# A change to a kernel

A Trainium2 kernel in raw Bass. Each change is traced through the code before it is run; then its result is given, and at the end why.

## The inputs

From the reference program:

~~~python
kernel_name = 'mk_early_fusion_d1_tok_img768_r4_0e612b'
~~~

The reference program's inputs, by name, type and shape:

~~~text
x: float32 [32, 3, 224, 224]
txt: float32 [32, 77, 192]
L0_tok_W: float32 [192, 3, 16, 16]
L0_tok_b: float32 [192]
L0_attn_dw_w: float32 [192, 1, 9]
L0_attn_pw_w: float32 [12, 16, 16]
L0_attn_pw_b: float32 [192]
L0_attn_ak_w: float32 [12, 9, 16]
L0_attn_ak_b: float32 [108]
L0_attn_pt_w: float32 [192, 192]
L0_attn_pt_b: float32 [192]
L0_ffn_Wg: float32 [192, 8]
L0_ffn_W1: float32 [8, 192, 1024]
L0_ffn_W2: float32 [8, 512, 192]
~~~

## The kernel

This version passes the check below. Parts that the changes do not touch are left out, as marked.

~~~python
import numpy as np
import concourse.bass as bass
from concourse import mybir
from contextlib import ExitStack
B, CIN, IMG, PATCH = 32, 3, 224, 16
GRID = IMG // PATCH
CURVE = 16
TI, TT, D = CURVE * CURVE, 77, 192
L = TI + TT
KC = CIN * PATCH * PATCH // 128
H, IPG, K = 12, 16, 9
PAD = (K - 1) // 2
D2 = D - 128
HA = 128 // IPG
HB = H - HA
E, TOPK, HID = 8, 2, 512
CAP = int(1.2 * B * L / E)
SLOT_TILE, CHUNK = 640, 128
# ... lines 19 to 27 left out
CT = [128, 128, TT]
ROW = 2 * D + H * K
SEG, R = 16, 21
LROWS = SEG * R + 2 * PAD
GIMG = 128 // SEG
NG = B // GIMG
RL = L - (SEG - 1) * R
SL = 7
NSL = R // SL
BIG = 1e30
NIT = NG + 1
# ... lines 39 to 45 stand in the diff
    rows = nc.dram_tensor("token_rows", (B, LROWS, ROW), fp32, kind="Internal").ap()
    xslots = nc.dram_tensor("expert_inputs", (NS, XW), u16, kind="Internal").ap()
    def wait(eng, sem, value):
        if isinstance(value, int) and value <= 0:
            return
        eng.wait_ge(sem, value)
# ... lines 52 to 54 left out
    with top:
# ... lines 56 to 59 left out
        sb, _, sem = allocator(top)
# ... lines 61 to 63 left out
        with st:
            sb, pb, sem = allocator(st)
            idn = sb("identity", [128, 128])
# ... lines 67 to 84 left out
            mv = sb("mean_var", [128, 6, 2])
            rs = sb("rstd", [128, 2, 6])
            tmp6 = sb("tmp6", [128, 2, 6])
# ... lines 88 to 95 stand in the diff
            kmax = sb("kmax", [128, R * H])
            ksum = sb("ksum", [128, R * H])
            krec = sb("krec", [128, R * H])
            prod = [sb(f"prod{n}", [128, SL * D]) for n in range(2)]
            xrow = sb("slot_rows", [128, R, XW], u16)
            xrow16 = xrow[:, :, :].bitcast(fp16)
            stats2 = sb("stats2", [128, R, 6])
# ... lines 103 to 111 stand in the diff
            lg, lg2, eq = sb("lg", [128, R, E]), sb("lg2", [128, R, E]), sb("eq", [128, R, E])
            m12, i12 = sb("m12", [128, TOPK, R]), sb("i12", [128, TOPK, R])
            oh = sb("onehot", [128, TOPK * E, R])
            ohv = sb("onehot_valid", [128, TOPK * E, R])
# ... lines 116 to 123 left out
            bankT = [pb(f"bankT{c}") for c in range(2)]
            bankK = [pb(f"bankK{c}") for c in range(2)]
            bankV = pb("bankV")
            bankN = pb("bankN")
# ... lines 128 to 130 left out
            fill_done = sem("fill_done")
            x_loaded = [sem(f"x_loaded{u}") for u in range(2)]
            txt_loaded = [sem(f"txt_loaded{u}") for u in range(2)]
            row_stored = [sem(f"row_stored{u}") for u in range(2)]
            conv_w_ready = sem("conv_w_ready")
            h_ready = sem("h_ready")
# ... lines 137 to 140 left out
            pool_step2 = sem("pool_step2")
# ... lines 142 to 145 left out
            key_ready = sem("key_ready")
            ca_done = sem("ca_done")
            v_ready = sem("v_ready")
# ... lines 149 to 161 stand in the diff
            h_stored = sem("h_stored")
            block = st.enter_context(nc.Block())
# ... lines 164 to 176 stand in the diff
            def turns_of(eng, body, peel):
                for it in range(peel):
                    body(it)
                with eng.Fori(peel, NIT - 1) as it:
                    body(it)
                body(NIT - 1)
            def last_pair(it, q):
                return first(it, NG - 1) and q == PPI - 1
            @block.sync
            def _(sp):
                def load_x(j, u):
                    sp.dma_start(xb[u][:, :, :], x[bass.ds(4 * j + 2 * u, 2), :, :].rearrange("b p f -> p b f"))\
                      .then_inc(x_loaded[u], 16)
                def load_txt(j, u):
                    wait(sp, row_stored[u], 64 * j)
# ... lines 192 to 194 left out
                def store(j, u):
                    p = 2 * j + u
                    sp.wait_ge(v_evac, 3 * p + 3)
                    sp.wait_ge(kern_evac, 3 * p + 3)
                    for m in range(2):
                        img = rows[bass.ds(2 * p + m, 1), :, :]
                        sp.dma_start(img[:, PAD:PAD + TI, :].rearrange("b (c p) f -> p (b c) f", p=128),
# ... lines 202 to 237 stand in the diff
                load_x(0, 1)
# ... lines 239 to 266 stand in the diff
                    nc.gpsimd.memset(cst[:, k, :], c).then_inc(cst_set, 1)
                pool.wait_ge(zeroed, 1)
                for v in range(2):
# ... lines 270 to 273 left out
                def layer_norm(mean, var, tmp, res, n, sem_, at):
                    TTn = nc.gpsimd.tensor_tensor
                    TTn(tmp[:, 0, :], var, cst[:, 1, 0:n], ALU.add).then_inc(sem_, 1)
                    pool.wait_ge(sem_, at + 1)
                    TTn(res[:, 0, :], tmp[:, 0, :], cst[:, 0, 0:n], ALU.pow).then_inc(sem_, 1)
                    pool.wait_ge(sem_, at + 2)
                    TTn(tmp[:, 1, :], mean, res[:, 0, :], ALU.mult).then_inc(sem_, 1)
                    pool.wait_ge(sem_, at + 3)
                    TTn(res[:, 1, :], tmp[:, 1, :], cst[:, 2, 0:n], ALU.mult).then_inc(sem_, 1)
                def pair_norm(p):
# ... lines 284 to 300 stand in the diff
                        nc.gpsimd.indirect_dma_start(
                            out=xslots[:, :], out_offset=bass.IndirectOffsetOnAxis(ap=idx[:, k, r:r + 1], axis=0),
                            in_=xrow[:, r, :], in_offset=None, bounds_check=NS - 1, oob_is_err=False)\
                            .then_inc(scattered, 16)
                    if part == 2:
                        pool.wait_ge(scattered, 16 * NSC * (g + 1))
# ... lines 307 to 319 stand in the diff
                    body(it)
                body(NG - 1)
                body(NIT - 1)
# ... lines 323 to 325 left out
            def _(act):
                act.wait_ge(zeroed, 1)
                act.dma_start(rows[:, 0:PAD, :], zeros[0:B, :].unsqueeze(1).to_broadcast([B, PAD, ROW]))\
                   .then_inc(fill_done, 16)
                tail = LROWS - PAD - L
                act.dma_start(rows[:, PAD + L:LROWS, :], zeros[0:B, :].unsqueeze(1).to_broadcast([B, tail, ROW]))\
                   .then_inc(fill_done, 16)
                act.dma_start(out[N:N + 2 * SLOT_TILE, :].rearrange("(p j) d -> p j d", p=CHUNK),
                              zeros[0:CHUNK, 0:D].unsqueeze(1).to_broadcast([CHUNK, 2 * SLOT_TILE // CHUNK, D]))\
                   .then_inc(fill_done, 16)
                act.wait_ge(empty_set, 2)
                tiles = xslots.rearrange("(e t p j) f -> e p t (j f)", t=TPE, p=CHUNK, e=E)
                for e in range(E):
                    for v in range(2):
                        act.dma_start(tiles[e][:, v::2, :], empty[v][:, :, :].rearrange("p j f -> p (j f)").unsqueeze(1)
                                      .to_broadcast([CHUNK, (TPE + 1 - v) // 2, SLOT_TILE // CHUNK * XW]))\
                           .then_inc(fill_done, 16)
                def normalise(p, u):
                    act.wait_ge(pool_step, NPOOL * (p + 1))
                    wait(act, tq_ready, 3 * p - 3)
                    for c in (0, 1, 2):
                        for m in range(2):
                            parts = [(0, 0, D)] if m == 0 else [(2 * 128, 0, 128), (D, 128, D2)]
                            for to, ch, n in parts:
                                last = nc.scalar.activation(
                                    qn[u][:, c, to:to + n], rowb[u][:, c, m, D + ch:D + ch + n], ACT.Identity,
                                    bias=rs[:, 1, 2 * c + m:2 * c + m + 1], scale=rs[:, 0, 2 * c + m:2 * c + m + 1])
                    last.then_inc(qn_ready, 1)
                def tiles_out(p, u):
                    for t in range(3):
                        act.wait_ge(tq_ready, 3 * p + t + 1)
                        if t == 0:
                            wait(act, ca_done, 3 * p - 3)
                        nc.scalar.copy(qT[u][:, t, PAD:PAD + L], bankT[(u + t) % 2][:, 0:L]).then_inc(qT_done, 1)
                def scores_out(p, j, u):
                    for c in range(3):
                        act.wait_ge(kern_ready, 3 * p + c + 1)
                        if c == 0:
                            wait(act, row_stored[u], 64 * j)
                        T = CT[c]
                        nc.scalar.copy(rowb[u][0:T, c, :, 2 * D:2 * D + HA * K],
                                       bankN[0:T, 0:2 * HA * K].rearrange("p (m k) -> p m k", m=2))
# ... lines 368 to 394 stand in the diff
                        if q == 3 and groups:
# ... lines 396 to 408 stand in the diff
                    body(it)
                body(NG - 1)
                body(NIT - 1)
            @block.vector
            def _(dve):
# ... lines 414 to 422 left out
                V.memset(zeros[:, :], 0.0).then_inc(zeroed, 1)
                dve.wait_ge(const_loaded, NCONST)
                V.tensor_copy(idn16[:, :], idn[:, :])
                for t in range(2):
                    for k in range(K):
                        last = V.tensor_scalar(conv_w[:, t, k, :], pw_sb[:, t, :], dw_sb[:, t, k:k + 1], None, ALU.mult)
                last.then_inc(conv_w_ready, 1)
                def norm(p, j, u):
                    wait(dve, row_stored[u], 64 * j)
                    for c in range(2):
                        dve.wait_ge(h_ready, 2 * p + c + 1)
# ... lines 434 to 439 left out
                    for c in (2, 0, 1):
                        for m in range(2):
                            last = V.bn_stats(stats[:, 2 * c + m, :], rowb[u][:, c, m, D:2 * D])
                    last.then_inc(stats_done, 1)
                    dve.wait_ge(stats_done, p + 1)
                    wait(dve, pool_step, NPOOL * p)
                    settled(dve)
                    for n in range(6):
                        last = V.bn_aggr(mv[:, n, :], stats[:, n, :])
                    last.then_inc(aggr_done, 1)
                def attend(p, u, t):
                    dve.wait_ge(key_ready, 3 * p + t + 1)
                    wait(dve, kern_ready, 3 * p - 3)
# ... lines 453 to 455 left out
                    T = CT[t]
# ... lines 457 to 466 left out
                    return counted[0]
                def after(g, k):
# ... lines 469 to 475 stand in the diff
                    a = done(V.tensor_reduce(kmax[:, :], kb[:, :, :], AX.X, ALU.max))
                    after(g, a)
                    V.tensor_tensor(kb[:, :, :], kb[:, :, :], kmax[:, :].unsqueeze(2).to_broadcast([128, R * H, K]),
                                    ALU.subtract).then_inc(sc_ready, 1)
                def softmax_end(g):
                    dve.wait_ge(sc_exp, g + 1)
                    a = done(V.tensor_reduce(ksum[:, :], kb[:, :, :], AX.X, ALU.add))
                    after(g, a)
                    a = done(V.reciprocal(krec[:, :], ksum[:, :]))
                    after(g, a)
                    a = done(V.tensor_tensor(kb[:, :, :], kb[:, :, :],
                                             krec[:, :].unsqueeze(2).to_broadcast([128, R * H, K]), ALU.mult))
                    after(g, a)
                def window(g, s):
                    acc = hg[:, SL * s:SL * (s + 1), :].rearrange("p a d -> p (a d)")
                    made, added = {}, {}
                    def mult(k):
                        if k >= 2:
                            after(g, added[k - 2])
                        made[k] = done(V.tensor_tensor(
                            prod[k % 2][:, :].rearrange("p (a d) -> p a d", d=IPG),
                            vx[:, (SL * s + k) * D:(SL * s + k + SL) * D].rearrange("p (a d) -> p a d", d=IPG),
                            kb[:, SL * s * H:SL * (s + 1) * H, k:k + 1].to_broadcast([128, SL * H, IPG]), ALU.mult))
                    def add(k):
# ... lines 500 to 520 stand in the diff
                    dve.wait_ge(lg_ready, g + 1)
                    a = done(V.tensor_copy(lg[:, :, :], bankN[:, 0:R * E].rearrange("p (r e) -> p r e", e=E)))
                    revv = rev[:, :].rearrange("p (r e) -> p r e", e=E)
# ... lines 524 to 545 left out
                    V.tensor_tensor(gap[:, :], m12[:, 1, :], m12[:, 0, :], ALU.subtract).then_inc(gap_ready, 1)
# ... lines 547 to 553 left out
                def places(g):
# ... lines 555 to 566 left out
                    dve.sem_inc(pre_read, 1)
# ... lines 568 to 588 left out
                    wait(dve, rows_sent, g)
# ... lines 590 to 594 left out
                    a = done(V.tensor_scalar(tid[:, :], tid[:, :], float(GIMG * L), None, ALU.add))
                norm(0, 0, 0)
# ... lines 597 to 621 stand in the diff
                    body(it)
                with dve.Fori(2, NIT - 2) as it:
# ... lines 624 to 627 left out
            def _(pe):
                T_ = nc.tensor
                def patch(p, j, u):
                    pe.wait_ge(x_loaded[u], 16 * (j + 1))
                    for c in range(2):
                        wait(pe, h_in_rows, 2 * p + c - 1)
                        for m in range(2):
                            for kc in range(KC):
                                mm = T_.matmul(bankH[c][:, m * D:(m + 1) * D],
                                               xb[u][:, m, kc * TI + c * 128:kc * TI + c * 128 + 128],
                                               wp_sb[:, kc, :], start=(kc == 0), stop=(kc == KC - 1))
                        mm.then_inc(h_ready, 1)
                def transposes(p, u):
                    pe.wait_ge(qn_ready, p + 1)
                    for t in range(3):
                        wait(pe, qT_done, 3 * p + t - 1)
                        for c in range(3):
                            T = CT[c]
                            mm = T_.transpose(bankT[(u + t) % 2][:, c * 128:c * 128 + T],
                                              qn[u][0:T, c, TILE_AT[t]:TILE_AT[t] + 128], idn[0:T, 0:T])
                        mm.then_inc(tq_ready, 1)
                def conv(p, u, t):
                    pe.wait_ge(qT_done, 3 * p + t + 1)
                    wait(pe, ca_done, 3 * p + t - 1)
                    for k in range(K):
                        mm = T_.matmul(bankK[(u + t) % 2][:, 0:L], conv_w[:, t // 2, k, :],
                                       qT[u][:, t, k:k + L], start=(k == 0), stop=(k == K - 1))
                    mm.then_inc(key_ready, 1)
                def values(p, u, c):
                    pe.wait_ge(qT_done, 3 * p + 3)
                    wait(pe, v_evac, 3 * p + c)
                    T, lo = CT[c], PAD + 128 * c
                    T_.matmul(bankV[0:T, 0:D], qT[u][:, 0, lo:lo + T], ptA_sb[:, :], start=True, stop=False)
                    T_.matmul(bankV[0:T, D:2 * D], qT[u][:, 1, lo:lo + T], ptA_sb[:, :], start=False, stop=False)
                    T_.matmul(bankV[0:T, 0:2 * D], qT[u][:, 2, lo:lo + T], ptB_sb[:, :], start=False, stop=True)\
                      .then_inc(v_ready, 1)
                def scores(p, u, c):
                    pe.wait_ge(ca_done, 3 * p + 3)
                    wait(pe, kern_evac, 3 * p + c)
                    T, n = CT[c], HA * K
                    for t in range(3):
                        mm = T_.matmul(bankN[0:T, t * n:(t + 1) * n], ca[u][:, t, 128 * c:128 * c + T],
# ... lines 670 to 696 stand in the diff
                    pe.wait_ge(v_evac, 3 * p + c)
                    T_.matmul(bankV[:, 0:16], low_sb[:, :], cnt[:, :], start=True, stop=True)
                    T_.matmul(bankV[:, 16:32], ones[:, 0:128], cnt[:, :], start=True, stop=True).then_inc(pre_ready, 1)
# ... lines 700 to 705 stand in the diff
                        logits(it - 1, 2 * NPAIR // 2 - 1)
                        counts_before(it - 1, NPAIR, 0)
# ... lines 708 to 728 stand in the diff
                for it in range(2):
                    body(it)
                with pe.Fori(2, NIT - 2) as it:
# ... lines 732 to 735 left out
        with st:
            sb, pb, sem = allocator(st)
            NJ, NCH = HID // 128, SLOT_TILE // CHUNK
# ... lines 739 to 743 left out
            NMETA = 5
# ... lines 745 to 781 left out
            def _(sp):
                def load_w(e):
                    for dst, src in ((wstage[:, 0:F1], W1[bass.ds(e, 1), 0:128, :].rearrange("e p f -> p (e f)")),
# ... lines 785 to 788 left out
                        sp.dma_start(dst, src).then_inc(w_loaded, 16)
                def body(i):
                    for t in range(BODY):
                        n, ee = BODY * i + t, t // TPE
                        wait(sp, xt_ready, n - 1)
                        wait(sp, meta_done, n - 1)
                        sp.dma_start(xin[t % 2][:, :, :], xslots[bass.ds(n * SLOT_TILE, SLOT_TILE), :]
                                     .rearrange("(p j) f -> p j f", j=NCH)).then_inc(xin_loaded[t % 2], 16)
                        if t % TPE == 1 and not (is_last(i) and ee == 1):
                            e = 2 * i + ee + 1
                            wait(sp, w_high, e)
                            wait(sp, w_low, e)
# ... lines 801 to 804 left out
            def _(pool):
                def body(i):
                    for t in range(BODY):
                        n, v = BODY * i + t, t % 2
                        pool.wait_ge(y_evac, NG2 * (n + 1))
                        if t % TPE == 0:
                            for v2 in range(2):
                                wait(pool, added[v2], adds(v2, i, t))
# ... lines 813 to 821 left out
            def _(act):
# ... lines 823 to 859 left out
            def _(dve):
# ... lines 861 to 881 left out
                def body(i):
                    for t in range(BODY):
# ... lines 884 to 889 left out
                        for lo, hi, k in parts:
                            last = V.tensor_scalar(wsl[t % NMETA][lo:hi, :],
# ... lines 892 to 921 left out
            def _(pe):
                T_ = nc.tensor
                def tr(i, t):
# ... lines 925 to 928 left out
                    for c in range(NCH):
                        for at, ch in ((0, 0), (SLOT_TILE, 128), (2 * SLOT_TILE, LOA)):
                            b, col = divmod(at + c * CHUNK, BX)
                            mm = T_.transpose(bankX[b][:, col:col + CHUNK], xin[v][:, c, ch:ch + 128].bitcast(fp16),
                                              idn16[:, :])
                    mm.then_inc(xt_ready, 1)
                def up(i, t):
# ... lines 936 to 941 left out
                    for j in range(NJ):
                        for m in range(2):
                            high, both, low = (xT[v][:, q * SLOT_TILE + m * HALF:q * SLOT_TILE + (m + 1) * HALF] for q in range(3))
                            for half, bank, ready, free in ((1, bankG, gate_ready, silu_done), (0, bankU, up_ready, prod_done)):
                                wait(pe, free, NU * n + 2 * j + m - 1)
                                lo = half * HID + j * 128
# ... lines 948 to 954 left out
                def down(i, t):
                    n, v, ee = BODY * i + t, t % 2, t // TPE
                    pe.wait_ge(lo_done, NJ * n + NJ)
                    for b in range(NG2):
                        wait(pe, y_evac, NG2 * n + b - 1)
                        for c in range(2 * b, min(2 * b + 2, NCH)):
                            cs = slice(c * CHUNK, (c + 1) * CHUNK)
                            o = bankY[(NG2 * t + b) % 2][:, (c % 2) * D:(c % 2 + 1) * D]
                            for j in range(NJ):
# ... lines 964 to 966 left out
                                mm = T_.matmul(o, hl[v][:, j, cs], wh[ee][:, ws], start=False, stop=(j == NJ - 1))
                        mm.then_inc(y_ready, 1)
# ... lines 969 to 994 left out
def _layout(a):
# ... lines 996 to 1013 left out
    ptt = np.asarray(a["L0_attn_pt_w"]).T
    ptBl = np.zeros((128, 2 * D), f)
    ptBl[:D2, :D] = ptt[128:]
# ... lines 1017 to 1022 stand in the diff
    slotbase = np.broadcast_to(np.array([e * CAPE + k * CAPK - 1 for k in range(TOPK) for e in range(E)]), (128, 16))
# ... lines 1024 to 1030 stand in the diff
    }
def kernel(**inputs):
    import concourse.bacc as _bacc
# ... lines 1034 to 1044 left out
~~~

## The check

Each version is built for the chip and then run in the instruction-level simulator with its race detector on. The run must end, and the outputs must be finite and agree with the reference within bounds. A version can fail by a data race, a semaphore race, a deadlock, NaN or inf, wrong values, a read of memory that it has not written, or a refusal by the build. The simulator fills memory that was never written with NaN and refuses most reads of bytes that still belong to an earlier tile.

## Change 1, to the kernel above

~~~diff
--- before.py
+++ after.py
@@ -39,7 +39,7 @@
 LOB, LOA, META = D, D + D2, 2 * D
 XW = META + 8
 WSCALE = 64.0
-def build(nc, x, txt, wpatch, tokb, dw, pw, pwb, akA, akB, akb, ptA, ptB, ptb, wg, W1, W2,
+def build(nc, x, txt, wpatch, tokb, dw, pw, pwb, akA, akB, akb, ptA, ptB, ptb, wg, wgpair, W1, W2,
           ident, lower, revrank, valid, slotbase, tokid, out):
     fp32, fp16, i32, u16 = mybir.dt.float32, mybir.dt.float16, mybir.dt.int32, mybir.dt.uint16
     ALU, ACT, AX = mybir.AluOpType, mybir.ActivationFunctionType, mybir.AxisListType
@@ -88,8 +88,7 @@
             cst = sb("pool_constants", [128, 3, R])
             zeros = sb("zeros", [128, ROW])
             empty = [sb(f"empty_slots{v}", [CHUNK, SLOT_TILE // CHUNK, XW], u16) for v in range(2)]
-            vx = sb("values_or_normed", [128, (R + 2 * PAD) * D])
-            xn = vx[:, 0:R * D].rearrange("p (r d) -> p r d", d=D)
+            vx = sb("window_values", [128, (R + 2 * PAD) * D])
             kb = sb("kb", [128, R * H, K])
             hg = sb("hidden_group", [128, R, D])
             akb_sb = sb("akb_sb", [128, H * K])
@@ -103,9 +102,8 @@
             mv2 = sb("mean_var2", [128, R, 2])
             rs2 = sb("rstd2", [128, 2, R])
             tmp21 = sb("tmp21", [128, 2, R])
-            xTa = [sb(f"xTa{n}", [128, 3 * 128]) for n in range(2)]
-            xTb = [sb(f"xTb{n}", [D2, 3 * 128]) for n in range(2)]
-            wgA, wgB = sb("wgA", [128, E]), sb("wgB", [D2, E])
+            xTr = [sb(f"xTr{n}", [128, 3 * 128]) for n in range(2)]
+            wgA, wgP = sb("wgA", [128, E]), sb("wgP", [128, 2 * E])
             low_sb, ones = sb("lower_sb", [128, 128]), sb("ones", [128, TOPK * E * R])
             rev, val, tid = sb("rev", [128, R * E]), sb("val", [128, R]), sb("token_numbers", [128, R])
             sbase = sb("sbase", [128, TOPK * E])
@@ -149,13 +147,15 @@
             v_evac = sem("v_evac")
             kern_ready = sem("kern_ready")
             kern_evac = sem("kern_evac")
-            g_loaded = sem("g_loaded")
+            vk_loaded = sem("vk_loaded")
+            hg_loaded = sem("hg_loaded")
             step = sem("vector_step")
             sc_ready, sc_exp = sem("sc_ready"), sem("sc_exp")
             window_done = sem("window_done")
             aggr2_done = sem("aggr2_done")
             xn_ready, xh_ready, xl_ready = sem("xn_ready"), sem("xh_ready"), sem("xl_ready")
             tr_ready, tr_evac, lg_ready, lg_read = sem("tr_ready"), sem("tr_evac"), sem("lg_ready"), sem("lg_read")
+            routed = sem("routed")
             gap_ready, ex_ready = sem("gap_ready"), sem("ex_ready")
             cnt_ready, pre_ready, pre_read = sem("cnt_ready"), sem("pre_ready"), sem("pre_read")
             idx_ready, scattered, rows_sent = sem("idx_ready"), sem("scattered"), sem("rows_sent")
@@ -164,13 +164,16 @@
             CONSTS = [(idn[:, :], ident), (wp_sb[:, :, :], wpatch), (tokb_sb[:, :], tokb), (dw_sb[:, :, :], dw),
                       (pw_sb[:, :, :], pw), (pwb_sb[:, :], pwb), (akA_sb[:, :], akA), (akB_sb[:, :], akB),
                       (ptA_sb[:, :], ptA), (ptB_sb[:, :], ptB), (ptb_sb[:, :], ptb),
-                      (akb_sb[:, :], akb), (wgA[:, :], wg[0:128, :]), (wgB[:, :], wg[128:D, :]), (low_sb[:, :], lower),
+                      (akb_sb[:, :], akb), (wgA[:, :], wg[0:128, :]), (wgP[:, :], wgpair), (low_sb[:, :], lower),
                       (rev[:, :], revrank), (val[:, :], valid), (sbase[:, :], slotbase), (tid[:, :], tokid)]
             NCONST = 16 * len(CONSTS)
             NFILL = 3 + 2 * E
             NPOOL = 4
-            NQ = R // 3
+            PAIRS = [min(2 * n, R - 2) for n in range(-(-R // 2))]
+            NQ = len(PAIRS)
+            GI3 = 2 * (GIMG // 2 - 1)
             NSC = TOPK * R
+            NHS = NSL * GIMG + GIMG
             PPI = GIMG // 2
             def first(it, n=0):
                 return isinstance(it, int) and it == n
@@ -202,36 +205,42 @@
                                      rowb[u][:, 0:2, m, :]).then_inc(row_stored[u], 16)
                         sp.dma_start(img[:, PAD + TI:PAD + L, :].rearrange("b p f -> p (b f)"),
                                      rowb[u][0:TT, 2, m, :]).then_inc(row_stored[u], 16)
-                def load_group(g):
-                    for u in range(2):
-                        sp.wait_ge(row_stored[u], 64 * (2 * g + 2))
-                    wait(sp, tr_ready, NQ * g)
-                    wait(sp, xh_ready, g)
-                    wait(sp, xl_ready, g)
-                    wait(sp, h_stored, 16 * 2 * GIMG * g)
-                    for m in range(GIMG):
+                def load_vk(g, lo, hi):
+                    sp.wait_ge(row_stored[0], 64 * (2 * g + 2 if hi > 4 else 2 * g + 1))
+                    sp.wait_ge(row_stored[1], 64 * (2 * g + 2 if hi > 6 else 2 * g + 1))
+                    wait(sp, window_done, NSL * g)
+                    for m in range(lo, hi):
                         seg = rows[bass.ds(g * GIMG + m, 1), :, :]
                         ps = slice(m * SEG, (m + 1) * SEG)
                         body = seg[:, PAD:PAD + SEG * R, :].rearrange("b (s r) f -> (b s) r f", r=R)
+                        sp.dma_start(kb[ps, :, :].rearrange("p (r h) k -> p r (h k)", h=H),
+                                     body[:, :, 2 * D:ROW]).then_inc(vk_loaded, 16)
                         sp.dma_start(vx[ps, 0:R * D].rearrange("p (r d) -> p r d", d=D),
                                      seg[:, 0:SEG * R, 0:D].rearrange("b (s r) f -> (b s) r f", r=R))\
-                          .then_inc(g_loaded, 16)
+                          .then_inc(vk_loaded, 16)
                         sp.dma_start(vx[ps, R * D:(R + 2 * PAD) * D].rearrange("p (r d) -> p r d", d=D),
                                      seg[:, 2 * PAD:2 * PAD + SEG * R, 0:D]
                                      .rearrange("b (s r) f -> (b s) r f", r=R)[:, R - 2 * PAD:R, :])\
-                          .then_inc(g_loaded, 16)
-                        sp.dma_start(hg[ps, :, :], body[:, :, D:2 * D]).then_inc(g_loaded, 16)
-                        sp.dma_start(kb[ps, :, :].rearrange("p (r h) k -> p r (h k)", h=H),
-                                     body[:, :, 2 * D:ROW]).then_inc(g_loaded, 16)
-                def store_group(g):
-                    sp.wait_ge(window_done, g + 1)
+                          .then_inc(vk_loaded, 16)
+                def load_hidden(g):
+                    wait(sp, tr_ready, NQ * g)
+                    wait(sp, xh_ready, NSL * g)
+                    wait(sp, xl_ready, NSL * g)
+                    for m in range(GIMG):
+                        seg = rows[bass.ds(g * GIMG + m, 1), :, :]
+                        sp.dma_start(hg[m * SEG:(m + 1) * SEG, :, :],
+                                     seg[:, PAD:PAD + SEG * R, D:2 * D].rearrange("b (s r) f -> (b s) r f", r=R))\
+                          .then_inc(hg_loaded, 16)
+                def store_slice(g, s):
+                    sp.wait_ge(window_done, NSL * g + s + 1)
                     full = (SEG - 1) * R
                     for m in range(GIMG):
                         dst = out[bass.ds((g * GIMG + m) * L, L), :]
-                        sp.dma_start(dst[0:full, :].rearrange("(s r) d -> s r d", r=R),
-                                     hg[m * SEG:(m + 1) * SEG - 1, :, :]).then_inc(h_stored, 16)
-                        sp.dma_start(dst[full:L, :].rearrange("(s r) d -> s r d", r=RL),
-                                     hg[(m + 1) * SEG - 1:(m + 1) * SEG, 0:RL, :]).then_inc(h_stored, 16)
+                        sp.dma_start(dst[0:full, :].rearrange("(s r) d -> s r d", r=R)[:, s * SL:(s + 1) * SL, :],
+                                     hg[m * SEG:(m + 1) * SEG - 1, s * SL:(s + 1) * SL, :]).then_inc(h_stored, 16)
+                        n = min((s + 1) * SL, RL) - s * SL
+                        sp.dma_start(dst[full + s * SL:full + s * SL + n, :].unsqueeze(0),
+                                     hg[(m + 1) * SEG - 1:(m + 1) * SEG, s * SL:s * SL + n, :]).then_inc(h_stored, 16)
                 load_x(0, 0)
                 for dst, src in CONSTS:
                     sp.dma_start(dst, src).then_inc(const_loaded, 16)
@@ -239,28 +248,39 @@
                 sp.wait_ge(zeroed, 1)
                 for u in range(2):
                     load_txt(0, u)
+                sp.wait_ge(h_ready, 2)
+                load_x(1, 0)
                 def body(it):
-                    if not first(it):
-                        if first(it, 1):
-                            sp.wait_ge(fill_done, 16 * NFILL)
-                        load_group(it - 1)
+                    pairs, groups = not first(it, NIT - 1), not first(it)
                     for q in range(PPI):
-                        if not first(it, NIT - 1):
+                        if pairs:
                             j, u = 2 * it + q // 2, q % 2
+                            if not (first(it, NG - 1) and q >= 1):
+                                sp.wait_ge(h_ready, 2 * (PPI * it + q + 1) + 2)
+                                load_x(j + 1 + u, 1 - u)
+                            if q == 3:
+                                if first(it):
+                                    sp.wait_ge(fill_done, 16 * NFILL)
+                                load_vk(it, 0, GI3)
+                        if groups and q == 1:
+                            store_slice(it - 1, 0)
+                        if pairs:
                             store(j, u)
                             if not (first(it, NG - 1) and q >= 2):
-                                sp.wait_ge(h_ready, 2 * (2 * j + u) + 2)
-                                load_x(j + 1, u)
                                 load_txt(j + 1, u)
-                        if q == 2 and not first(it):
-                            store_group(it - 1)
+                        if groups and q == 1:
+                            store_slice(it - 1, 1)
+                        if groups and q == 2:
+                            store_slice(it - 1, 2)
+                    if pairs:
+                        load_vk(it, GI3, GIMG)
+                        load_hidden(it)
                 for it in range(2):
                     body(it)
                 with sp.Fori(2, NIT - 2) as it:
                     body(it)
                 body(NG - 1)
                 body(NIT - 1)
-                sp.wait_ge(h_stored, 16 * 2 * B)
             @block.gpsimd
             def _(pool):
                 for k, c in enumerate((-0.5, EPS, -1.0)):
@@ -284,17 +304,21 @@
                     pool.wait_ge(aggr_done, p + 1)
                     wait(pool, qn_ready, p)
                     layer_norm(mv[:, :, 0], mv[:, :, 1], tmp6, rs, 6, pool_step, NPOOL * p)
-                def group_norm(g):
-                    pool.wait_ge(aggr2_done, g + 1)
-                    layer_norm(mv2[:, :, 0], mv2[:, :, 1], tmp21, rs2, R, pool_step2, NPOOL * g)
-                    pool.wait_ge(xh_ready, g + 1)
-                    nc.gpsimd.tensor_tensor(xrow16[:, :, LOB:LOA], xn[:, :, 128:D], xrow16[:, :, 128:D], ALU.subtract)
-                    nc.gpsimd.tensor_tensor(xrow16[:, :, LOA:META], xn[:, :, 0:128], xrow16[:, :, 0:128], ALU.subtract)\
+                def group_norm(g, s):
+                    ss = slice(s * SL, (s + 1) * SL)
+                    pool.wait_ge(aggr2_done, NSL * g + s + 1)
+                    layer_norm(mv2[:, ss, 0], mv2[:, ss, 1], tmp21[:, :, ss], rs2[:, :, ss], SL, pool_step2,
+                               NPOOL * (NSL * g + s))
+                def low_parts(g, s):
+                    ss = slice(s * SL, (s + 1) * SL)
+                    pool.wait_ge(xh_ready, NSL * g + s + 1)
+                    nc.gpsimd.tensor_tensor(xrow16[:, ss, LOB:LOA], hg[:, ss, 128:D], xrow16[:, ss, 128:D], ALU.subtract)
+                    nc.gpsimd.tensor_tensor(xrow16[:, ss, LOA:META], hg[:, ss, 0:128], xrow16[:, ss, 0:128], ALU.subtract)\
                         .then_inc(xl_ready, 1)
                 def scatter(g, part):
                     if part == 0:
                         pool.wait_ge(idx_ready, g + 1)
-                        pool.wait_ge(xl_ready, g + 1)
+                        pool.wait_ge(xl_ready, NSL * g + NSL)
                         settled(pool)
                     for n in range(part * NSC // 3, (part + 1) * NSC // 3):
                         k, r = n // R, n % R
@@ -307,13 +331,24 @@
                         pool.sem_inc(rows_sent, 1)
                 pair_norm(0)
                 def body(it):
+                    older = not first(it) and not first(it, 1)
                     for q in range(PPI):
+                        g = it - 1
+                        if older and q < 2:
+                            scatter(it - 2, 2 * q)
+                        if q == 1 and not first(it):
+                            group_norm(g, 0)
                         if not first(it, NIT - 1) and not last_pair(it, q):
                             pair_norm(PPI * it + q + 1)
-                        if q < 3 and not first(it) and not first(it, 1):
-                            scatter(it - 2, q)
+                        if older and q == 0:
+                            scatter(it - 2, 1)
+                        if q == 1 and not first(it):
+                            group_norm(g, 1)
+                            low_parts(g, 0)
                         if q == 2 and not first(it):
-                            group_norm(it - 1)
+                            low_parts(g, 1)
+                            group_norm(g, 2)
+                            low_parts(g, 2)
                 for it in range(2):
                     body(it)
                 with pool.Fori(2, NIT - 2) as it:
@@ -368,27 +403,33 @@
                         nc.scalar.copy(rowb[u][0:T, c, :, 2 * D + HA * K:ROW],
                                        bankN[0:T, 2 * HA * K:2 * H * K].rearrange("p (m k) -> p m k", m=2))\
                           .then_inc(kern_evac, 1)
-                def normalise_group(g):
-                    act.wait_ge(pool_step2, NPOOL * (g + 1))
-                    for r in range(R):
-                        last = nc.scalar.activation(xn[:, r, :], hg[:, r, :], ACT.Identity,
+                def normalise_slice(g, s):
+                    act.wait_ge(pool_step2, NPOOL * (NSL * g + s + 1))
+                    act.wait_ge(h_stored, 32 * GIMG * (NSL * g + s + 1))
+                    for r in range(s * SL, (s + 1) * SL):
+                        last = nc.scalar.activation(hg[:, r, :], hg[:, r, :], ACT.Identity,
                                                     bias=rs2[:, 1, r:r + 1], scale=rs2[:, 0, r:r + 1])
                     last.then_inc(xn_ready, 1)
-                    act.wait_ge(xn_ready, g + 1)
-                    wait(act, rows_sent, g)
-                    nc.scalar.copy(xrow16[:, :, 0:D], xn[:, :, :]).then_inc(xh_ready, 1)
+                    act.wait_ge(xn_ready, NSL * g + s + 1)
+                    if s == 0:
+                        wait(act, rows_sent, g)
+                    ss = slice(s * SL, (s + 1) * SL)
+                    nc.scalar.copy(xrow16[:, ss, 0:D], hg[:, ss, :]).then_inc(xh_ready, 1)
                 def routing_out(g):
                     for n in range(NQ):
                         act.wait_ge(tr_ready, NQ * g + n + 1)
-                        wait(act, lg_ready, g)
-                        nc.scalar.copy(xTa[n % 2][:, :], bankT[0][:, 0:384])
-                        nc.scalar.copy(xTb[n % 2][:, :], bankT[1][0:D2, 0:384]).then_inc(tr_evac, 1)
+                        if n == 0:
+                            wait(act, lg_ready, g)
+                        if n > 1:
+                            act.wait_ge(routed, NQ * g + n - 1)
+                        nc.scalar.copy(xTr[n % 2][:, :], bankT[n % 2][:, 0:384]).then_inc(tr_evac, 1)
                 def body(it):
+                    pairs, groups = not first(it, NIT - 1), not first(it)
                     for q in range(PPI):
                         p, j, u = PPI * it + q, 2 * it + q // 2, q % 2
-                        pairs, groups = not first(it, NIT - 1), not first(it)
-                        if pairs:
-                            tiles_out(p, u)
+                        more = pairs and not last_pair(it, q)
+                        if more:
+                            normalise(p + 1, 1 - u)
                         if q == 0 and groups:
                             act.wait_ge(sc_ready, it)
                             nc.scalar.activation(kb[:, :, :], kb[:, :, :], ACT.Exp).then_inc(sc_exp, 1)
@@ -396,13 +437,17 @@
                             routing_out(it - 1)
                             act.wait_ge(gap_ready, it)
                             nc.scalar.activation(ex[:, :], gap[:, :], ACT.Exp).then_inc(ex_ready, 1)
+                        if more:
+                            tiles_out(p + 1, 1 - u)
                         if pairs:
                             scores_out(p, j, u)
-                            if not last_pair(it, q):
-                                normalise(p + 1, (u + 1) % 2)
-                        if q == 2 and groups:
-                            normalise_group(it - 1)
+                        if groups and q == 1:
+                            normalise_slice(it - 1, 0)
+                            normalise_slice(it - 1, 1)
+                        if groups and q == 2:
+                            normalise_slice(it - 1, 2)
                 normalise(0, 0)
+                tiles_out(0, 0)
                 for it in range(2):
                     body(it)
                 with act.Fori(2, NIT - 2) as it:
@@ -469,7 +514,7 @@
                     dve.wait_ge(step, g * per_group[0] + k if per_group else k)
                 def softmax_top(g):
                     counted[0] = 0
-                    dve.wait_ge(g_loaded, 16 * 4 * GIMG * (g + 1))
+                    dve.wait_ge(vk_loaded, 16 * 3 * GIMG * (g + 1))
                     kbf = kb[:, :, :].rearrange("p (r h) k -> p r (h k)", h=H)
                     a = done(V.tensor_tensor(kbf, kbf, akb_sb[:, :].unsqueeze(1).to_broadcast([128, R, H * K]), ALU.add))
                     after(g, a)
@@ -500,21 +545,27 @@
                         after(g, max(made[k], added.get(k - 1, 0)))
                         added[k] = done(V.tensor_tensor(acc, acc, prod[k % 2][:, :], ALU.add))
                     mult(0)
+                    yield
                     for k in range(1, K):
                         mult(k)
+                        yield
+                        if s == 0 and k == 1:
+                            dve.wait_ge(hg_loaded, 16 * GIMG * (g + 1))
                         add(k - 1)
+                        yield
                     add(K - 1)
                     after(g, added[K - 1])
-                def group_stats(g):
+                    yield
+                def slice_stats(g, s):
                     settled(dve)
-                    for r in range(R):
+                    for r in range(s * SL, (s + 1) * SL):
                         ins = V.bn_stats(stats2[:, r, :], hg[:, r, :])
-                        if r == 0:
+                        if r == s * SL:
                             ins.then_inc(window_done, 1)
                     a = done(ins)
                     after(g, a)
                     settled(dve)
-                    for r in range(R):
+                    for r in range(s * SL, (s + 1) * SL):
                         ins = V.bn_aggr(mv2[:, r, :], stats2[:, r, :])
                     ins.then_inc(aggr2_done, 1)
                 def top_two(g):
@@ -597,25 +648,31 @@
                 def body(it):
                     pairs, groups = not first(it, NIT - 1), not first(it)
                     g = it - 1
+                    sums = [window(g, s) for s in range(NSL)]
+                    def part(s, n):
+                        for _ in range(n):
+                            next(sums[s])
+                    beside = {
+                        (0, 1): lambda: softmax_top(g),
+                        (0, 2): lambda: (softmax_end(g), part(0, 6)),
+                        (0, 3): lambda: part(0, 12),
+                        (1, 0): lambda: (slice_stats(g, 0), part(1, 6)),
+                        (1, 1): lambda: part(1, 6),
+                        (1, 2): lambda: (part(1, 6), slice_stats(g, 1)),
+                        (1, 3): lambda: part(2, 9),
+                        (2, 0): lambda: part(2, 5),
+                        (2, 1): lambda: (part(2, 4), slice_stats(g, 2)),
+                        (3, 2): lambda: (top_two(g), places(g)),
+                    } if groups else {}
                     for q in range(PPI):
                         p, j, u = PPI * it + q, 2 * it + q // 2, q % 2
-                        if pairs and not last_pair(it, q):
-                            norm(p + 1, j + u, (u + 1) % 2)
-                        if q == 0 and groups:
-                            softmax_top(g)
-                        if q == 3 and groups:
-                            top_two(g)
-                        for t in range(3):
-                            if q == 3 and t == 2 and groups:
-                                places(g)
-                            if pairs:
+                        for t in range(4):
+                            if (q, t) in beside:
+                                beside[q, t]()
+                            if t == 0 and pairs and not last_pair(it, q):
+                                norm(p + 1, j + u, 1 - u)
+                            if t < 3 and pairs:
                                 attend(p, u, t)
-                        if q < 3 and groups:
-                            if q == 0:
-                                softmax_end(g)
-                            window(g, q)
-                            if q == 2:
-                                group_stats(g)
                     if groups and not per_group:
                         per_group.append(counted[0])
                 for it in range(2):
@@ -670,27 +727,27 @@
                                        (akB_sb if t == 2 else akA_sb)[:, :], start=True, stop=True)
                     mm.then_inc(kern_ready, 1)
                 def logits(g, p):
-                    pe.wait_ge(xn_ready, g + 1)
                     pe.wait_ge(qT_done, 3 * p + 3)
                     pe.wait_ge(kern_evac, 3 * p)
-                    for n in range(NQ):
+                    for n, r in enumerate(PAIRS):
+                        pe.wait_ge(xn_ready, NSL * g + (r + 1) // SL + 1)
+                        if n > 1:
+                            pe.wait_ge(tr_evac, NQ * g + n - 1)
+                        for i in range(2):
+                            T_.transpose(bankT[n % 2][:, i * 128:(i + 1) * 128], hg[:, r + i, 0:128], idn[:, :])
+                        T_.transpose(bankT[n % 2][:, 256:384], hg[:, r:r + 2, 128:D], idn[:, :]).then_inc(tr_ready, 1)
                         if n:
-                            pe.wait_ge(tr_evac, NQ * g + n)
-                        for j in range(3):
-                            r = 3 * n + j
-                            T_.transpose(bankT[0][:, j * 128:(j + 1) * 128], xn[:, r, 0:128], idn[:, :])
-                            mm = T_.transpose(bankT[1][0:D2, j * 128:(j + 1) * 128], xn[:, r, 128:D], idn[:, :])
-                        mm.then_inc(tr_ready, 1)
-                        if n:
-                            route(n - 1)
-                    pe.wait_ge(tr_evac, NQ * g + NQ)
-                    route(NQ - 1).then_inc(lg_ready, 1)
-                def route(n):
-                    for j in range(3):
-                        r = 3 * n + j
-                        o = bankN[:, r * E:(r + 1) * E]
-                        T_.matmul(o, xTa[n % 2][:, j * 128:(j + 1) * 128], wgA[:, :], start=True, stop=False)
-                        mm = T_.matmul(o, xTb[n % 2][:, j * 128:(j + 1) * 128], wgB[:, :], start=False, stop=True)
+                            route(g, n - 1)
+                    route(g, NQ - 1).then_inc(lg_ready, 1)
+                def route(g, n):
+                    r = PAIRS[n]
+                    pe.wait_ge(tr_evac, NQ * g + n + 1)
+                    for i in range(2):
+                        T_.matmul(bankN[:, (r + i) * E:(r + i + 1) * E], xTr[n % 2][:, i * 128:(i + 1) * 128], wgA[:, :],
+                                  start=True, stop=False)
+                    mm = T_.matmul(bankN[:, r * E:(r + 2) * E], xTr[n % 2][:, 256:384], wgP[:, :], start=False, stop=True)
+                    if n < NQ - 1:
+                        mm.then_inc(routed, 1)
                     return mm
                 def counts_before(g, p, c):
                     pe.wait_ge(cnt_ready, g + 1)
@@ -700,6 +757,7 @@
                 pe.wait_ge(const_loaded, NCONST)
                 pe.wait_ge(zeroed, 1)
                 patch(0, 0, 0)
+                transposes(0, 0)
                 def body(it):
                     pairs, groups = not first(it, NIT - 1), not first(it)
                     if not pairs:
@@ -708,21 +766,25 @@
                         return
                     for q in range(PPI):
                         p, j, u = PPI * it + q, 2 * it + q // 2, q % 2
+                        routing = q == 3 and groups
                         if not last_pair(it, q):
-                            patch(p + 1, j + u, (u + 1) % 2)
-                        transposes(p, u)
+                            patch(p + 1, j + u, 1 - u)
                         if first(it) and q == 0:
                             pe.wait_ge(conv_w_ready, 1)
-                        if q == 3 and groups:
+                        conv(p, u, 0)
+                        values(p, u, 0)
+                        conv(p, u, 1)
+                        values(p, u, 1)
+                        if routing:
                             logits(it - 1, p)
-                        for t in range(3):
-                            if q == 3 and t == 2 and groups:
-                                counts_before(it - 1, p, 2)
-                            conv(p, u, t)
-                            if q == 3 and t == 2 and groups:
-                                pe.wait_ge(pre_read, it)
-                            values(p, u, t)
-                        if q == 3 and groups:
+                        conv(p, u, 2)
+                        if routing:
+                            counts_before(it - 1, p, 2)
+                            pe.wait_ge(pre_read, it)
+                        values(p, u, 2)
+                        if not last_pair(it, q):
+                            transposes(p + 1, 1 - u)
+                        if routing:
                             pe.wait_ge(lg_read, it)
                         for c in range(3):
                             scores(p, u, c)
@@ -1017,6 +1079,10 @@
     ptBl[D2:, D:] = ptt[128:]
     def rep(v, n=1):
         return np.broadcast_to(np.tile(np.asarray(v), n), (128, n * len(v)))
+    wgate = np.asarray(a["L0_ffn_Wg"])
+    wgpair = np.zeros((128, 2 * E), f)
+    wgpair[:D2, :E] = wgate[128:]
+    wgpair[D2:, E:] = wgate[128:]
     revrank = np.broadcast_to(np.tile(E - np.arange(E), R), (128, R * E)).astype(f)
     valid = np.array([[(p % SEG) * R + r < L for r in range(R)] for p in range(128)]).astype(f)
     tokid = np.array([[(p // SEG) * L + (p % SEG) * R + r for r in range(R)] for p in range(128)]).astype(f)
@@ -1024,7 +1090,7 @@
     return {
         "x": xs, "txt": np.asarray(a["txt"]), "wpatch": wt, "tokb": rep(a["L0_tok_b"], 2), "dw": dwl, "pw": pwl,
         "pwb": pwbl, "akA": akl[0], "akB": akl[1], "akb": rep(a["L0_attn_ak_b"]), "ptA": ptt[:128], "ptB": ptBl,
-        "ptb": rep(a["L0_attn_pt_b"], 2), "wg": np.asarray(a["L0_ffn_Wg"]), "W1": np.asarray(a["L0_ffn_W1"]),
+        "ptb": rep(a["L0_attn_pt_b"], 2), "wg": wgate, "wgpair": wgpair, "W1": np.asarray(a["L0_ffn_W1"]),
         "W2": np.asarray(a["L0_ffn_W2"]), "ident": np.eye(128, dtype=f),
         "lower": np.triu(np.ones((128, 128), f), 1), "revrank": revrank, "valid": valid,
         "slotbase": slotbase.astype(f), "tokid": tokid,
~~~

### Trace

1. The hunks, in order.
 - `build` gains `wgpair`.
 - `vx` loses its alias `xn`; normed rows now live in `hg`.
 - `xTa/xTb/wgB` give way to `xTr` and `wgP`.
 - `g_loaded` splits into `vk_loaded` and `hg_loaded`; `routed` is new.
 - `CONSTS` loads `wgP`; `PAIRS`, `NQ`, `GI3` and `NHS` are set.
 - SP: `load_vk`, `load_hidden`, `store_slice`, earlier `load_x`, final `h_stored` wait removed.
 - Pool: `group_norm` and `low_parts` per slice, scatter reordered.
 - ACT: `normalise_slice` in place in `hg`, `routing_out` with `routed`, `normalise`/`tiles_out` one pair ahead.
 - DVE: `window` becomes a generator, `slice_stats`, `beside` table.
 - PE: `logits`/`route` by row pairs in `bankT`/`bankN`, transposes one pair ahead.
 - Host: `wgpair`.

2. Constants. R=21, SL=7, NSL=3, GIMG=8, B=32, so NG=4, NIT=5, PPI=4. `PAIRS` is 0,2,...,18,19, so NQ=11, and row 19 is done twice. `GI3`=6. `NHS`=32 is unused in the printed lines. Groups run as g=it-1, for it=1 (peeled), 2 (Fori), 3, 4.

3. Space and operands. `xTa`+`xTb` held four tiles of 1536 bytes per partition; `xTr` holds two. `wgP` has 64 bytes where `wgB` had 32. Total falls. `hg[:, r:r+2, 128:D]` is 128 partitions by 2x64, and its transpose gives rows 0-63 for token r and 64-127 for r+1. `wgpair` is block diagonal with `wgate[128:]` in both blocks, which matches. `wgP` is covered by `const_loaded`.

4. Does the generator run to its end? Yields are 1 + 2*8 + 1 = 18. Slice 0: 6+12. Slice 1: 6+6+6. Slice 2: 9+5+4. Each is 18, so every window is complete before its `slice_stats`. `counted[0]` is reset in `softmax_top`, before any part of the group. Closed.

5. Loads. `load_x(j+1+u, 1-u)` at q with pair p loads pair p+3 after `h_ready` 2(p+1)+2, so `patch(p+1)` has left that buffer. Pairs 0,1,2 come first, and p=12 loads pair 15, the last. `load_vk(it, 0, 6)` at q=3 asks `row_stored[0]` 64*(2g+2) and `row_stored[1]` 64*(2g+1), covering pairs 0,1,2, six images. Its guard `window_done` 3g is reached at q=2, t=1 of the same `it`. `vk_loaded` adds 3*16 per image, and the reader asks 16*3*8*(g+1). All agree.

6. `h_stored`. A slice posts 2*8*16=256, and ACT waits `32 * GIMG * (NSL * g + s + 1)`, also 256 per slice. Can slice 1's increments meet slice 0's wait? SP issues `store_slice(it-1, 1)` after `store(j, u)` and `load_txt`, whose waits concern `kern_evac`, `v_evac` and `row_stored`; `window_done` 3g+2 comes from DVE. ACT's `scores_out` precedes `normalise_slice(it-1, 0)`, so none of these proves that ACT has passed its wait for 256. The Trainium skill's page on DMA warns that with two DMAs in flight on one semaphore a count can be met by the later one's early engine completions. This is a possible semaphore race between slices 0 and 1. Slice 2 is safe: `store` at q=2 waits `kern_evac` that ACT posts after `normalise_slice(it-1, 1)`. It stands as possible, depending on how the detector judges it.

7. `route` on `bankN`. For each pair, i=0 writes row r with `start=True, stop=False`, i=1 writes row r+1 with `start=True`, then `wgP` adds to both with `start=False`. The Trainium skill's PSUM page says that a first matmul clears the bits of the whole bank in the quadrants it writes. So i=1 clears row r's bits, and the third matmul overwrites row r, losing the `wgA` share. `values` relies on this very rule with `start=False` on `bankV[0:T, D:2 * D]`. Row 20 and the odd rows below 19 keep their sums; the even rows up to 18, and row 19 in its second pass, do not. Gate logits would be wrong for about half the tokens, if the run gets to its end.

8. `routed`. Increment: `if n < NQ - 1: mm.then_inc(routed, 1)`, so 10 per group, while the last route posts `lg_ready`. Wait on ACT: `if n > 1: act.wait_ge(routed, NQ * g + n - 1)`, with an offset of 11 per group. Do these drift apart?
 - g=0, n=2: needs 1, given by route 0. n=10: needs 9, given by routes 0..8. Passes.
 - g=1: base 10. n=2 needs 12, so routes 0 and 1. Route 1 needs `tr_evac` 11+2, i.e. evacuations 0 and 1, both made. It is issued after the n=2 transposes, which need only `tr_evac` 12. Passes, one later than intended. n=10 needs 20: routes 0..9, also reachable.
 - g=2: base 20. n=2 needs 22+1=23, so routes 0, 1 and 2.

9. Can PE reach route 2 of g=2 while ACT stands at n=2? PE order is transposes 2, route 1, transposes 3, route 2. Transposes at n=3 wait `tr_evac` NQ*g+2=24, reached with evacuations 0 and 1. Route 2 waits `tr_evac` NQ*g+3=25, the evacuation that ACT posts only after its wait on `routed` 23. PE has posted 22. ACT waits on PE and PE on ACT. No other printed line increments `routed`, and the returned `mm` of route 10 gets only `lg_ready`. The cycle holds on every schedule, at it=3.

10. Remaining places. `tr_evac` is 11 per group and `tr_ready` 11 per group; both agree with NQ*g. `xn_ready`, `xh_ready`, `xl_ready`, `aggr2_done` are 3 per group and waited so. `bankT` reuse: route(10) waits `tr_evac` 11(g+1) before `transposes(p + 1)`. `xn_ready` for r=19 needs slice (20)//7=2, index 3. The early `transposes(0, 0)` is matched by `tiles_out(0, 0)`. `load_hidden` waits `tr_ready` NQ*g and both row copies, so `hg` is free.

11. Ranking. The deadlock in `routed` is certain at the third group, before any output comparison. The overwritten logits are certain too. The `h_stored` ambiguity arises from the first group and could be reported earlier, but it is only possible. The forecast is a hang, with ACT at `routed` 23 and PE at `tr_evac` 25.

Verdict before the run: it deadlocks (chance of passing: 2 in 100).

### Result

The version was refused by the build.

~~~text
AssertionError: matmul: the stationary operand (lhsT) lowers to [[4032, 128], [192, 2], [1, 64]], which must be a [K, M] pattern with exactly one free dimension (got 3 dims including the partition dim); slice or rearrange lhsT so its free dims merge (the compiler back end: "RHS AP can only have one free dimension")
  line 684, in build: @block.tensor
  line 792, in _: body(it)
  line 779, in body: logits(it - 1, p)
  line 738, in logits: T_.transpose(bankT[n % 2][:, 256:384], hg[:, r:r + 2, 128:D], idn[:, :]).then_inc(tr_ready, 1)
~~~

## Trying a fix

The build refuses the third transpose in `logits`. Its stationary operand `hg[:, r:r + 2, 128:D]` takes 64 columns from each of two rows that lie 192 elements apart, hence `[192, 2], [1, 64]`: two free dimensions, where one is allowed. The 4032 is R*D, the partition step. Step 3 checked only the shape. The change's merged transpose set it off. Two transposes of 64 columns, to partitions 0-63 and 64-127, give the same tile, so `xTr` and `wgP` stay as they are.

The refusal also hid the cycle of steps 8 and 9, the cleared bits of step 7 and the shared count of step 6. They need a wait stepped by NQ - 1, one `start` per pair, and one `h_stored` semaphore per slice.

~~~diff
--- before.py
+++ after.py
@@ -160,5 +160,5 @@
             cnt_ready, pre_ready, pre_read = sem("cnt_ready"), sem("pre_ready"), sem("pre_read")
             idx_ready, scattered, rows_sent = sem("idx_ready"), sem("scattered"), sem("rows_sent")
-            h_stored = sem("h_stored")
+            h_stored = [sem(f"h_stored{s}") for s in range(NSL)]
             block = st.enter_context(nc.Block())
             CONSTS = [(idn[:, :], ident), (wp_sb[:, :, :], wpatch), (tokb_sb[:, :], tokb), (dw_sb[:, :, :], dw),
@@ -238,8 +238,8 @@
                         dst = out[bass.ds((g * GIMG + m) * L, L), :]
                         sp.dma_start(dst[0:full, :].rearrange("(s r) d -> s r d", r=R)[:, s * SL:(s + 1) * SL, :],
-                                     hg[m * SEG:(m + 1) * SEG - 1, s * SL:(s + 1) * SL, :]).then_inc(h_stored, 16)
+                                     hg[m * SEG:(m + 1) * SEG - 1, s * SL:(s + 1) * SL, :]).then_inc(h_stored[s], 16)
                         n = min((s + 1) * SL, RL) - s * SL
                         sp.dma_start(dst[full + s * SL:full + s * SL + n, :].unsqueeze(0),
-                                     hg[(m + 1) * SEG - 1:(m + 1) * SEG, s * SL:s * SL + n, :]).then_inc(h_stored, 16)
+                                     hg[(m + 1) * SEG - 1:(m + 1) * SEG, s * SL:s * SL + n, :]).then_inc(h_stored[s], 16)
                 load_x(0, 0)
                 for dst, src in CONSTS:
@@ -406,5 +406,5 @@
                 def normalise_slice(g, s):
                     act.wait_ge(pool_step2, NPOOL * (NSL * g + s + 1))
-                    act.wait_ge(h_stored, 32 * GIMG * (NSL * g + s + 1))
+                    act.wait_ge(h_stored[s], 32 * GIMG * (g + 1))
                     for r in range(s * SL, (s + 1) * SL):
                         last = nc.scalar.activation(hg[:, r, :], hg[:, r, :], ACT.Identity,
@@ -422,5 +422,5 @@
                             wait(act, lg_ready, g)
                         if n > 1:
-                            act.wait_ge(routed, NQ * g + n - 1)
+                            act.wait_ge(routed, (NQ - 1) * g + n - 1)
                         nc.scalar.copy(xTr[n % 2][:, :], bankT[n % 2][:, 0:384]).then_inc(tr_evac, 1)
                 def body(it):
@@ -736,5 +736,7 @@
                         for i in range(2):
                             T_.transpose(bankT[n % 2][:, i * 128:(i + 1) * 128], hg[:, r + i, 0:128], idn[:, :])
-                        T_.transpose(bankT[n % 2][:, 256:384], hg[:, r:r + 2, 128:D], idn[:, :]).then_inc(tr_ready, 1)
+                        for i in range(2):
+                            mm = T_.transpose(bankT[n % 2][i * D2:(i + 1) * D2, 256:384], hg[:, r + i, 128:D], idn[:, :])
+                        mm.then_inc(tr_ready, 1)
                         if n:
                             route(g, n - 1)
@@ -745,5 +747,5 @@
                     for i in range(2):
                         T_.matmul(bankN[:, (r + i) * E:(r + i + 1) * E], xTr[n % 2][:, i * 128:(i + 1) * 128], wgA[:, :],
-                                  start=True, stop=False)
+                                  start=(i == 0), stop=False)
                     mm = T_.matmul(bankN[:, r * E:(r + 2) * E], xTr[n % 2][:, 256:384], wgP[:, :], start=False, stop=True)
                     if n < NQ - 1:
~~~

Each stationary operand now has one free dimension, and `tr_ready` still counts 11 per group on the last transpose. ACT waits for routes 0 to n - 2, both rows of a pair keep their `wgA` share, and each slice counts its own 256 increments. The main risk is the output that starts at partition 64, a column tile that no other printed line uses. Two more semaphores are a small risk, and left-out lines might name `h_stored`. Chance of passing: 75 in 100.

The patched version was refused by the build.

~~~text
DOES NOT COMPILE: (Matmult: I-4544)Source Kernel "kernel:"File "kernel.py",line 739 [INTERNAL_ERROR] [NCC_IBIR151] PSUM partition on transpose matrix multiplication outputs must be 0, got partition 64 instead!
[cut]
~~~

### A second try, on top of the first

The first cause was right and the free-dimension refusal is gone; the patch fell short. The build now refuses line 739, the patch's transpose: for i = 1 its output starts at partition i * D2 = 64, and a float32 transpose's output must start at partition 0. The rest of the message is cut.

One transpose cannot read both rows, and two cannot be stacked by partition. Both 64-column halves therefore go to partitions 0-63, at columns 256-383 and 384-511 of `bankT`, and `xTr` widens to 4 * 128. `route` then multiplies each half by `wgP[0:D2, 0:E]`, which is `wgate[128:]`. Each row finishes its own `start` pair before the next row begins. An identity matmul into partition 64 might also do, but this kernel already used 64-partition transposes.

~~~diff
--- before.py
+++ after.py
@@ -103,5 +103,5 @@
             rs2 = sb("rstd2", [128, 2, R])
             tmp21 = sb("tmp21", [128, 2, R])
-            xTr = [sb(f"xTr{n}", [128, 3 * 128]) for n in range(2)]
+            xTr = [sb(f"xTr{n}", [128, 4 * 128]) for n in range(2)]
             wgA, wgP = sb("wgA", [128, E]), sb("wgP", [128, 2 * E])
             low_sb, ones = sb("lower_sb", [128, 128]), sb("ones", [128, TOPK * E * R])
@@ -423,5 +423,6 @@
                         if n > 1:
                             act.wait_ge(routed, (NQ - 1) * g + n - 1)
-                        nc.scalar.copy(xTr[n % 2][:, :], bankT[n % 2][:, 0:384]).then_inc(tr_evac, 1)
+                        nc.scalar.copy(xTr[n % 2][:, 0:256], bankT[n % 2][:, 0:256])
+                        nc.scalar.copy(xTr[n % 2][0:D2, 256:512], bankT[n % 2][0:D2, 256:512]).then_inc(tr_evac, 1)
                 def body(it):
                     pairs, groups = not first(it, NIT - 1), not first(it)
@@ -737,5 +738,5 @@
                             T_.transpose(bankT[n % 2][:, i * 128:(i + 1) * 128], hg[:, r + i, 0:128], idn[:, :])
                         for i in range(2):
-                            mm = T_.transpose(bankT[n % 2][i * D2:(i + 1) * D2, 256:384], hg[:, r + i, 128:D], idn[:, :])
+                            mm = T_.transpose(bankT[n % 2][0:D2, (2 + i) * 128:(3 + i) * 128], hg[:, r + i, 128:D], idn[:, :])
                         mm.then_inc(tr_ready, 1)
                         if n:
@@ -746,7 +747,8 @@
                     pe.wait_ge(tr_evac, NQ * g + n + 1)
                     for i in range(2):
-                        T_.matmul(bankN[:, (r + i) * E:(r + i + 1) * E], xTr[n % 2][:, i * 128:(i + 1) * 128], wgA[:, :],
-                                  start=(i == 0), stop=False)
-                    mm = T_.matmul(bankN[:, r * E:(r + 2) * E], xTr[n % 2][:, 256:384], wgP[:, :], start=False, stop=True)
+                        o = bankN[:, (r + i) * E:(r + i + 1) * E]
+                        T_.matmul(o, xTr[n % 2][:, i * 128:(i + 1) * 128], wgA[:, :], start=True, stop=False)
+                        mm = T_.matmul(o, xTr[n % 2][0:D2, (2 + i) * 128:(3 + i) * 128], wgP[0:D2, 0:E],
+                                       start=False, stop=True)
                     if n < NQ - 1:
                         mm.then_inc(routed, 1)
~~~

Every transpose now has one free dimension and an output at partition 0, and `tr_evac`, `tr_ready` and `routed` keep their counts. `xTr` takes 4096 bytes per partition in all, below the 6144 of the old `xTa` and `xTb`. The four blocks fill 512 columns, one whole bank, and `pb` likely allocates that. No run has yet reached the simulator, so a race that the refusals hid is the remaining risk. Chance of passing: 80 in 100.

The patched version passed the check.

The run confirms the patched version as a whole, in the check and not on a chip; the hunks for steps 6, 7 and 9 were not tested alone. The patch cures both refusals but gives up the merged low-half transpose and matmul, and leaves `wgP[D2:, :]` and `wgP[:, E:]` loaded and unread. "One transpose cannot read both rows" is too broad: one contiguous run across the row boundary has a single free dimension, though it takes other columns and would need other gate weights. The first try's "one `start` per pair" was not needed either: the patch that passed starts both rows, but ends each row's sum before the next row starts.

## Why change 1 failed

The rule that decides the case comes from the build: the stationary operand's free dimensions must merge into one. The Trainium skill's TensorE page gives a transpose as `out = in.T @ identity`, so the transposed data is the stationary operand. The second refusal adds a rule for the other side: the output of these float32 transposes must start at partition 0.

The kernel before the change kept both: it transposed one `r` at a time, `xn[:, r, 0:128]` and `xn[:, r, 128:D]`, and wrote the second to `bankT[1][0:D2, ...]`.

On a chip. The build refuses this version, so no program exists and nothing reaches a chip.

The trace in hindsight. Step 3 went wrong. It wrote of `hg[:, r:r+2, 128:D]` that it "is 128 partitions by 2x64" and checked only that the output rows match `wgpair`. It took for granted that a transpose input may have two free dimensions. So step 11's forecast of a hang was false as well: the build refuses the version before anything can run.

Step 6 left slices 0 and 1 as a possible race. By the code it is a real one: slice 1's increments are ordered neither after ACT's wait nor after slice 0's increments. It also errs on slice 2: at the last `it`, `pairs` is false, so no `store` waits on `kern_evac` before `store_slice(it-1, 2)`.

The counts of steps 8 and 9 (`routed` 23 wanted, 22 posted) and the `start` argument of step 7 hold by the code and the PSUM page, but no run showed either fault, since the build stopped first. The patched version mends all three places.

To carry over. When a change alters what a TensorE transpose or matmul reads as its stationary operand, or where a float32 transpose writes, write the operand's step and count list from the tile's shape and check that the free dimensions merge into one, and that a float32 transpose's output starts at partition 0, before following any semaphores.
